# A change to a kernel

A Trainium2 kernel in raw Bass. Each change is traced through the code before it is run; then its result is given, and at the end why.

## The inputs

The reference program's inputs, by name, type and shape:

~~~text
L0_attn_X: float32 [16, 512, 128]
L0_attn_Wq: float32 [128, 128]
L0_attn_bq: float32 [128]
L0_attn_Wk: float32 [128, 128]
L0_attn_bk: float32 [128]
L0_attn_Wv: float32 [128, 128]
L0_attn_bv: float32 [128]
L0_ffn_gate_weight: float32 [8, 128]
L0_ffn_gate_bias: float32 [8]
L0_ffn_up_weights: float32 [8, 64, 128]
L0_ffn_down_weights: float32 [8, 128, 64]
L0_ffn_shared_up_weight: float32 [256, 128]
L0_ffn_shared_down_weight: float32 [128, 256]
~~~

## The kernel

This version passes the check below.

~~~python
from contextlib import ExitStack
import concourse.bass as bass
from concourse import mybir
ALU = mybir.AluOpType
ACT = mybir.ActivationFunctionType
AX = mybir.AxisListType
F32 = mybir.dt.float32
BF16 = mybir.dt.bfloat16
F16 = mybir.dt.float16
I32 = mybir.dt.int32
P = 128
EPS_LN = 1e-5
EPS_TOPK = 1e-20
ROUTED_SCALE = 2.5
MASKED = -1e30
SMALLEST = 1.17549435e-38
EXPONENT_BITS = 0x7F800000
WEIGHT_FLOOR = 1e-18
UNIT_FLOOR = 1e-30
RMAX = bass.bass_isa.ReduceOp.max
HI, LO = 0, 1
def layer_program(nc, X, XT, Wq, Wk, WvT, bq, bk, bv, gateT, gate_bias, up, down, out):
    SEQ, T, E = X.shape
    NT = T // P
    NB = up.shape[1]
    NX = gateT.shape[1]
    SH = NB - 4
    GROUP = NX // 2
    SCALE = float(E) ** -0.5
    S_AT = [sum(T - P * i for i in range(j)) for j in range(NT + 1)]
    with ExitStack() as ctx:
        def sb(name, shape, dt=F32):
            return ctx.enter_context(nc.sbuf_tensor(name, shape, dt))
        def pb(name, cols=512):
            return ctx.enter_context(nc.psum_tensor(name, [P, cols], F32))
        def sem(name):
            return ctx.enter_context(nc.semaphore(name))
        def row(vector):
            return vector.rearrange("(a n) -> a n", a=1)
        def column(vector):
            return vector.rearrange("(p a) -> p a", a=1)
        def tokens(tensor, k):
            return tensor[bass.ds(k, 1)].rearrange("a (t p) e -> p (a t) e", p=P)
        wq_sb, wk_sb = sb("wq_sb", [P, E]), sb("wk_sb", [P, E])
        wvr = sb("wvr", [P, E + 1])
        bq_sb, bk_sb = sb("bq_sb", [P, 1]), sb("bk_sb", [P, 1])
        bq_wide = sb("bq_wide", [P, P])
        bvr = sb("bvr", [P, E + 1])
        m_sb = sb("m_sb", [P, E])
        c_sb = sb("c_sb", [P, 1])
        gate_sb = sb("gate_sb", [P, NX])
        gbias = sb("gbias", [P, NX])
        up_sb = sb("up_sb", [P, NB, P])
        down_sb = sb("down_sb", [P, NB, E])
        gate_parts = sb("gate_parts", [P, 2, NX], F16)
        up_parts = sb("up_parts", [P, 2, NB, P], F16)
        down_parts = sb("down_parts", [P, 2, NB, E], F16)
        largest, largest_all = sb("largest", [P, 3]), sb("largest_all", [P, 3])
        floor2, over2 = sb("floor2", [P, 3]), sb("over2", [P, 3])
        neg_gate_unit, up_unit2, ffn_unit = sb("neg_gate_unit", [P, 1]), sb("up_unit2", [P, 1]), sb("ffn_unit", [P, 1])
        ident = sb("ident", [P, P])
        ident16, mask16 = sb("ident16", [P, P], BF16), sb("mask16", [P, P], BF16)
        ident_half = sb("ident_half", [P, P], F16)
        tie = sb("tie", [P, NX, NX])
        minus_half, eps_ln = sb("minus_half", [P, NT]), sb("eps_ln", [P, NT])
        weight_floor = sb("weight_floor", [P, 1])
        x_sb = [sb(f"x_sb{i}", [P, NT, E]) for i in range(2)]
        xT = [sb(f"xT{i}", [P, T]) for i in range(2)]
        wT = sb("wT", [P, T])
        v_sb = sb("v_sb", [P, NT, E + 1])
        vn = sb("vn", [P, NT, E])
        probsT = sb("probsT", [P, S_AT[NT]])
        neg_max, shift = sb("neg_max", [P, NT]), sb("shift", [P, NT])
        prob_sum, prob_inv = sb("prob_sum", [P, NT]), sb("prob_inv", [P, NT])
        y_sb = sb("y_sb", [P, NT, E])
        x1 = [sb(f"x1_{i}", [P, NT, E]) for i in range(4)]
        x1_parts = sb("x1_parts", [P, 2, NT, E], F16)
        x1T = [sb(f"x1T{i}", [P, 2, T], F16) for i in range(2)]
        z_sb = sb("z_sb", [P, NT, E])
        z_out = [sb(f"z_out{i}", [P, NT, E]) for i in range(2)]
        stats = [sb(f"stats{i}", [P, NT, 6]) for i in range(2)]
        mean_var = [sb(f"mean_var{i}", [P, NT, 2]) for i in range(2)]
        var_eps = [sb(f"var_eps{i}", [P, NT]) for i in range(2)]
        rstd = [sb(f"rstd{i}", [P, NT]) for i in range(2)]
        exp_neg = sb("exp_neg", [P, NT, NX])
        one_plus = sb("one_plus", [P, NT, NX])
        score = sb("score", [P, NT, NX])
        biased = sb("biased", [P, NT, NX])
        pair_sum = sb("pair_sum", [P, 2 * NT, 6])
        group_score = sb("group_score", [P, NT, 2])
        group_mask = sb("group_mask", [P, NT, 2])
        masked = sb("masked", [P, NT, NX])
        diff = sb("diff", [P, NT, NX, NX])
        ahead = sb("ahead", [P, NT, NX, NX])
        rank = sb("rank", [P, NT, NX])
        chosen = sb("chosen", [P, NT, NX])
        weight_sum, weight_den, weight_inv = sb("weight_sum", [P, NT]), sb("weight_den", [P, NT]), sb("weight_inv", [P, NT])
        weight = sb("weight", [P, NT, NX])
        log_weight, root_guess = sb("log_weight", [P, NT, NX]), sb("root_guess", [P, NT, NX])
        guess2, newton = sb("guess2", [P, NT, NX]), sb("newton", [P, NT, NX])
        guess_weight = sb("guess_weight", [P, NT, NX])
        root, root_wide = sb("root", [P, NT, NX]), sb("root_wide", [P, NT * NX, P // NX])
        rootT = sb("rootT", [P, T])
        g_sb = [sb(f"g_sb{i}", [P, T]) for i in range(2)]
        r2_sb = [sb(f"r2_sb{i}", [P, T]) for i in range(2)]
        r2 = [sb(f"r2_{i}", [P, 2, T], F16) for i in range(3)]
        bank_a, bank_b = pb("bank_a"), pb("bank_b")
        bank_s = [pb("bank_s0"), pb("bank_s1")]
        bank_o, bank_y = pb("bank_o"), pb("bank_y")
        bank_h = [pb("bank_h0"), pb("bank_h1")]
        scores_in, values_in, experts_in = sem("scores_in"), sem("values_in"), sem("experts_in")
        x_in = [sem(f"x_in{i}") for i in range(2)]
        xT_in = [sem(f"xT_in{i}") for i in range(2)]
        stored = [sem(f"stored{i}") for i in range(2)]
        parts_set, parts_hi, largest_set = sem("parts_set"), sem("parts_hi"), sem("largest_set")
        pool_const, bq_spread, setup_made, setup_kept = sem("pool_const"), sem("bq_spread"), sem("setup_made"), sem("setup_kept")
        w_made, w_kept = sem("w_made"), sem("w_kept")
        v_made, v_kept, v_scaled = sem("v_made"), sem("v_kept"), sem("v_scaled")
        s_made, max_set, shift_set = sem("s_made"), sem("max_set"), sem("shift_set")
        exp_done, inv_set, o_made = sem("exp_done"), sem("inv_set"), sem("o_made")
        y_set, y_bn = sem("y_set"), sem("y_bn")
        y_stats, y_scale, x1_set = sem("y_stats"), sem("y_scale"), sem("x1_set")
        x1_hi, x1_lo = sem("x1_hi"), sem("x1_lo")
        x1T_made, x1T_kept = sem("x1T_made"), sem("x1T_kept")
        logits_made, exp_neg_set = sem("logits_made"), sem("exp_neg_set")
        route, inverted, weight_set = sem("route"), sem("inverted"), sem("weight_set")
        log_set, guess_set, root_set = sem("log_set"), sem("guess_set"), sem("root_set")
        root_spread = sem("root_spread")
        rootT_made, rootT_kept = sem("rootT_made"), sem("rootT_kept")
        relu_set, g_set = sem("relu_set"), sem("g_set")
        h_made, down_done = sem("h_made"), sem("down_done")
        r2_hi, r2_lo = sem("r2_hi"), sem("r2_lo")
        z_sum, z_bn = sem("z_sum"), sem("z_bn")
        z_stats, z_scale, z_set = sem("z_stats"), sem("z_scale"), sem("z_set")
        GATE_PARTS, PARTS = 9, 11
        ROUTE = 13
        PRODUCTS = ((HI, HI), (LO, HI), (HI, LO))
        def after(eng, signal, per, k, n):
            count = k * per + n
            if not isinstance(count, int) or count > 0:
                eng.wait_ge(signal, count)
        def after_alone(eng, signal, per, k, n):
            count = k * per + n
            if not isinstance(count, int):
                count = eng.lower_val(count)
            if not isinstance(count, int) or count > 0:
                eng.wait_ge(pool_const, 9)
                eng.wait_ge(signal, count)
        def after_gated(eng, c, b):
            if 0 <= b < SH:
                after(eng, relu_set, SH, c, b + 1)
            elif b >= SH:
                after(eng, g_set, NB - SH, c, b - SH + 1)
            elif b < 0:
                after(eng, g_set, NB - SH, c, b + 1)
        def is_step(k, n):
            return isinstance(k, int) and k == n
        def run(eng, step):
            for k in range(4):
                step(k, k % 4, k // 2, "ABCD"[:k + 1])
            with eng.Fori(1, SEQ // 4) as turn:
                for n in range(4):
                    step(turn * 4 + n, n, turn * 2 + n // 2, "ABCD")
            for n, k in enumerate(range(SEQ, SEQ + 3)):
                step(k, k % 4, k // 2, "ABCD"[n + 1:])
        block = ctx.enter_context(nc.Block())
        @block.sync
        def _(sp):
            sp.dma_start(wq_sb[:], Wq).then_inc(scores_in, 16)
            sp.dma_start(wk_sb[:], Wk).then_inc(scores_in, 16)
            sp.dma_start(bk_sb[:], column(bk)).then_inc(scores_in, 16)
            sp.dma_start(bq_sb[:], column(bq)).then_inc(scores_in, 16)
            sp.dma_start(xT[0][:], XT[0]).then_inc(xT_in[0], 16)
            sp.dma_start(wvr[:, 0:E], WvT).then_inc(values_in, 16)
            sp.dma_start(bvr[:, 0:E], row(bv).to_broadcast([P, E])).then_inc(values_in, 16)
            sp.dma_start(gate_sb[:], gateT).then_inc(experts_in, 16)
            sp.dma_start(up_sb[:], up).then_inc(experts_in, 16)
            sp.dma_start(down_sb[:], down).then_inc(experts_in, 16)
            sp.dma_start(gbias[:], row(gate_bias).to_broadcast([P, NX])).then_inc(experts_in, 16)
            sp.dma_start(xT[1][:], XT[1]).then_inc(xT_in[1], 16)
            sp.dma_start(x_sb[0][:], tokens(X, 0)).then_inc(x_in[0], 16)
            sp.dma_start(x_sb[1][:], tokens(X, 1)).then_inc(x_in[1], 16)
            def load(k, par):
                after(sp, s_made, NT, k - 2, NT)
                after(sp, v_made, 2, k - 2, 2)
                sp.dma_start(xT[par][:], XT[bass.ds(k, 1)].rearrange("a p t -> (a p) t")).then_inc(xT_in[par], 16)
                after(sp, y_set, 1, k - 2, 1)
                sp.dma_start(x_sb[par][:], tokens(X, k)).then_inc(x_in[par], 16)
            def store(k, par):
                after(sp, z_set, 1, k, 1)
                sp.dma_start(tokens(out, k), z_out[par][:]).then_inc(stored[par], 16)
            def step(k, par, loads=True, stores=True):
                if stores:
                    store(k - 3, 1 - par)
                if loads:
                    load(k + 2, par)
            for k in range(4):
                step(k, k % 2, stores=k >= 3)
            with sp.Fori(2, SEQ // 2 - 1) as turn:
                step(turn * 2, 0)
                step(turn * 2 + 1, 1)
            for k in range(SEQ - 2, SEQ + 3):
                step(k, k % 2, loads=False)
            for par in range(2):
                sp.wait_ge(stored[par], 16 * (SEQ // 2 + 1))
        @block.gpsimd
        def _(pool):
            pool.memset(ident[:], 0.0).then_inc(pool_const, 1)
            pool.memset(mask16[:], 0.0).then_inc(pool_const, 1)
            pool.memset(tie[:], SMALLEST).then_inc(pool_const, 1)
            pool.memset(minus_half[:], -0.5)
            pool.memset(z_out[0][:, 0, 0:1], 0.0).then_inc(stored[0], 16)
            pool.memset(z_out[1][:, 0, 0:1], 0.0).then_inc(stored[1], 16)
            pool.memset(eps_ln[:], EPS_LN).then_inc(pool_const, 1)
            pool.wait_ge(pool_const, 4)
            pool.affine_select(out=ident[:], in_=ident[:], compare_op=ALU.not_equal, fill=1.0, base=0,
                               pattern=[[-1, P]], channel_multiplier=1).then_inc(pool_const, 1)
            pool.affine_select(out=mask16[:], in_=mask16[:], compare_op=ALU.is_ge, fill=MASKED, base=0,
                               pattern=[[1, P]], channel_multiplier=-1).then_inc(pool_const, 1)
            pool.affine_select(out=tie[:], in_=tie[:], compare_op=ALU.is_ge, fill=0.0, base=0,
                               pattern=[[-1, NX], [1, NX]], channel_multiplier=0).then_inc(pool_const, 1)
            pool.wait_ge(pool_const, 7)
            pool.tensor_copy(ident_half[:], ident[:]).then_inc(pool_const, 1)
            pool.tensor_copy(ident16[:], ident[:]).then_inc(pool_const, 1)
            pool.wait_ge(largest_set, 1)
            pool.partition_all_reduce(largest_all[:], largest[:], P, RMAX).then_inc(largest_set, 1)
            def low_part(c, b):
                after(pool, r2_hi, NB, c, b + 1)
                pool.tensor_tensor(r2[b % 3][:, LO], r2_sb[b % 2][:], r2[b % 3][:, HI], ALU.subtract).then_inc(r2_lo, 1)
            def rank_differences(m):
                after(pool, route, ROUTE, m, 7)
                pool.tensor_tensor(diff[:], masked[:].unsqueeze(2).to_broadcast([P, NT, NX, NX]),
                                   masked[:].unsqueeze(3).to_broadcast([P, NT, NX, NX]), ALU.subtract).then_inc(route, 1)
            def routing_weight(m):
                after(pool, inverted, 1, m, 1)
                after(pool, root_set, 4, m, -3)
                pool.tensor_tensor(weight[:], chosen[:], weight_inv[:].unsqueeze(2).to_broadcast([P, NT, NX]), ALU.mult)\
                    .then_inc(weight_set, 1)
            def root_of_weight(c):
                after(pool, guess_set, 1, c, 1)
                after(pool, root_spread, 1, c, 0)
                pool.tensor_tensor(guess_weight[:], root_guess[:], weight[:], ALU.mult).then_inc(root_set, 1)
                after(pool, root_set, 4, c, 1)
                pool.tensor_tensor(guess2[:], guess_weight[:], root_guess[:], ALU.mult).then_inc(root_set, 1)
                after_alone(pool, root_set, 4, c, 2)
                pool.tensor_scalar(newton[:], guess2[:], -0.5, 1.5, ALU.mult, ALU.add).then_inc(root_set, 1)
                after(pool, root_set, 4, c, 3)
                pool.tensor_tensor(root[:], newton[:], guess_weight[:], ALU.mult).then_inc(root_set, 1)
            def token_scale(k, n, scale_set, per):
                pool.tensor_tensor(var_eps[n][:], mean_var[n][:, :, 1], eps_ln[:], ALU.add).then_inc(scale_set, 1)
                after(pool, scale_set, per, k, 1)
                pool.tensor_tensor(rstd[n][:], var_eps[n][:], minus_half[:], ALU.pow).then_inc(scale_set, 1)
            def step(k, turn4, half_k, stages):
                A, B, C, D = (x in stages for x in "ABCD")
                m, c, d, par = k - 1, k - 2, k - 3, turn4 % 2
                if C:
                    routing_weight(c)
                    root_of_weight(c)
                    low_part(c, 0)
                if B:
                    after(pool, x1_hi, 1, m, 1)
                    pool.tensor_tensor(x1_parts[:, LO], x1[(turn4 - 1) % 4][:], x1_parts[:, HI], ALU.subtract)\
                        .then_inc(x1_lo, 1)
                if C:
                    low_part(c, 1)
                    low_part(c, 2)
                if A:
                    after(pool, inv_set, 1, k, 1)
                    after(pool, v_kept, 2, k, 2)
                    after(pool, o_made, 1, k, 0)
                    pool.tensor_tensor(vn[:], v_sb[:, :, 0:E], prob_inv[:].unsqueeze(2).to_broadcast([P, NT, E]), ALU.mult)\
                        .then_inc(v_scaled, 1)
                if D:
                    after(pool, z_stats, 1, d, 1)
                    after(pool, z_set, 1, d, 0)
                    token_scale(d, 1, z_scale, 2)
                if C:
                    low_part(c, 3)
                    low_part(c, 4)
                if B:
                    rank_differences(m)
                if C:
                    low_part(c, 5)
                if A:
                    after(pool, y_stats, 1, k, 1)
                    after(pool, x1_set, 1, k, 0)
                    token_scale(k, 0, y_scale, 2)
            run(pool, step)
        @block.scalar
        def _(act):
            act.preload_act_table_set("natural_log_exp_and_others")
            act.wait_ge(setup_made, 1)
            act.mul(m_sb[:], bank_a[:, 0:E], SCALE).then_inc(setup_kept, 1)
            act.wait_ge(setup_made, 2)
            act.mul(c_sb[:], bank_b[:, 0:1], SCALE)
            act.mul(wvr[:, E:E + 1], bank_b[:, 1:2], SCALE)
            act.mul(bvr[:, E:E + 1], bank_b[:, 2:3], SCALE).then_inc(setup_kept, 1)
            act.wait_ge(setup_kept, 2)
            def high_parts():
                act.wait_ge(parts_set, GATE_PARTS)
                act.mul(up_parts[:, HI], up_sb[:], over2[:, 1:2]).then_inc(parts_hi, 1)
                act.mul(down_parts[:, HI], down_sb[:], over2[:, 2:3]).then_inc(parts_hi, 1)
            def exponentials(k, j):
                n = T - P * j
                after(act, shift_set, NT, k, j + 1)
                after(act, o_made, 1, k, 0)
                act.activation(probsT[:, S_AT[j]:S_AT[j] + n], bank_s[j % 2][:, 0:n], ACT.Exp,
                               bias=shift[:, j:j + 1], accum_out=prob_sum[:, j:j + 1]).then_inc(exp_done, 1)
            def shared_relu(c, b):
                after(act, h_made, NB, c, b + 1)
                after(act, r2_hi, NB, c, b - 1)
                act.activation(g_sb[b % 2][:], bank_h[b % 2][:], ACT.Relu).then_inc(relu_set, 1)
            def square(c, b):
                after_gated(act, c, b)
                after(act, r2_lo, NB, c, b - 1)
                after(act, down_done, NB, c, b - 2)
                act.activation(r2_sb[b % 2][:], g_sb[b % 2][:], ACT.Square)
                act.activation(r2[b % 3][:, HI], g_sb[b % 2][:], ACT.Square).then_inc(r2_hi, 1)
            def step(k, turn4, half_k, stages):
                A, B, C, D = (x in stages for x in "ABCD")
                m, c, d, par = k - 1, k - 2, k - 3, turn4 % 2
                if D:
                    square(d, 3)
                if C:
                    after(act, logits_made, 1, c, 1)
                    after(act, weight_set, 1, c, 0)
                    act.activation(exp_neg[:], bank_b[:, 0:NT * NX].rearrange("p (t e) -> p t e", e=NX), ACT.Exp,
                                   scale=neg_gate_unit[:, 0:1]).then_inc(exp_neg_set, 1)
                if D:
                    square(d, 4)
                if A:
                    if is_step(k, 1):
                        high_parts()
                    after(act, w_made, 1, k, 1)
                    act.activation(wT[:], bank_a[:], ACT.Identity, bias=c_sb[:, 0:1]).then_inc(w_kept, 1)
                if D:
                    square(d, 5)
                if C:
                    shared_relu(c, 0)
                    square(c, 0)
                    shared_relu(c, 1)
                if A:
                    exponentials(k, 0)
                if C:
                    after(act, weight_set, 1, c, 1)
                    act.activation(log_weight[:], weight[:], ACT.Ln, bias=weight_floor[:, 0:1]).then_inc(log_set, 1)
                    after(act, log_set, 1, c, 1)
                    after(act, root_set, 4, c, 0)
                    act.activation(root_guess[:], log_weight[:], ACT.Exp, scale=-0.5).then_inc(guess_set, 1)
                if A:
                    exponentials(k, 1)
                if C:
                    square(c, 1)
                    after(act, root_set, 4, c, 4)
                    after(act, rootT_made, 1, c, 0)
                    act.copy(root_wide[:], root[:].rearrange("p t e -> p (t e)").unsqueeze(2)
                             .to_broadcast([P, NT * NX, P // NX])).then_inc(root_spread, 1)
                if B:
                    after(act, x1_set, 1, m, 1)
                    after(act, x1T_made, 1, m, 0)
                    act.copy(x1_parts[:, HI], x1[(turn4 - 1) % 4][:]).then_inc(x1_hi, 1)
                if C:
                    after(act, rootT_made, 1, c, 1)
                    after(act, g_set, NB - SH, c, 0)
                    act.copy(rootT[:], bank_b[:]).then_inc(rootT_kept, 1)
                if A:
                    exponentials(k, 2)
                    exponentials(k, 3)
                if C:
                    square(c, 2)
                if B:
                    after(act, x1T_made, 1, m, 1)
                    after(act, h_made, NB, c, 0)
                    act.copy(x1T[1 - par][:].rearrange("p a t -> p (a t)"), bank_o[:].bitcast(F16)).then_inc(x1T_kept, 1)
            run(act, step)
        @block.vector
        def _(dve):
            dve.memset(weight_floor[:], WEIGHT_FLOOR)
            dve.wait_ge(scores_in, 16 * 4)
            dve.tensor_copy(bq_wide[:], bq_sb[:, 0:1].to_broadcast([P, P])).then_inc(bq_spread, 1)
            dve.wait_ge(experts_in, 16 * 4)
            for n, w in enumerate((gate_sb, up_sb, down_sb)):
                flat = w[:] if n == 0 else w[:].rearrange("p b c -> p (b c)")
                last = dve.tensor_reduce(largest[:, n:n + 1], flat, AX.X, ALU.max, apply_absolute_value=True)
            last.then_inc(largest_set, 1)
            dve.wait_ge(setup_kept, 2)
            dve.wait_ge(values_in, 16 * 2)
            dve.wait_ge(pool_const, 9)
            parts = [0]
            def prepared(instruction):
                parts[0] += 1
                instruction.then_inc(parts_set, 1)
                dve.wait_ge(parts_set, parts[0])
            def low_of(n, w, halves):
                prepared(dve.scalar_tensor_tensor(out=halves[:, LO], in0=w[:], scalar=over2[:, n:n + 1], in1=halves[:, HI],
                                                  op0=ALU.mult, op1=ALU.subtract))
            def split_gate():
                dve.wait_ge(largest_set, 2)
                prepared(dve.tensor_scalar(largest[:], largest_all[:], UNIT_FLOOR, None, ALU.max))
                prepared(dve.tensor_scalar(floor2[:].bitcast(I32), largest[:].bitcast(I32), EXPONENT_BITS, None, ALU.bitwise_and))
                prepared(dve.reciprocal(over2[:], floor2[:]))
                prepared(dve.tensor_scalar(over2[:], over2[:], 0.5, None, ALU.mult))
                prepared(dve.tensor_scalar(neg_gate_unit[:], floor2[:, 0:1], -2.0, None, ALU.mult))
                prepared(dve.tensor_tensor(up_unit2[:], floor2[:, 1:2], floor2[:, 1:2], ALU.mult))
                prepared(dve.scalar_tensor_tensor(out=ffn_unit[:], in0=up_unit2[:], scalar=8.0, in1=floor2[:, 2:3],
                                                  op0=ALU.mult, op1=ALU.mult))
                prepared(dve.tensor_scalar(gate_parts[:, HI], gate_sb[:], over2[:, 0:1], None, ALU.mult))
                low_of(0, gate_sb, gate_parts)
                assert parts[0] == GATE_PARTS
            def split_experts():
                dve.wait_ge(parts_hi, 2)
                low_of(1, up_sb, up_parts)
                low_of(2, down_sb, down_parts)
                assert parts[0] == PARTS
            fours = biased[:].rearrange("p t (g i) -> p (t g) i", i=GROUP)
            fours_mask = group_mask[:].rearrange("p t g -> p (t g)").unsqueeze(2).to_broadcast([P, 2 * NT, GROUP])
            def route_link(m, n):
                after(dve, route, ROUTE, m, n)
                if n == 0:
                    after(dve, exp_neg_set, 1, m, 1)
                    last = dve.tensor_scalar(one_plus[:], exp_neg[:], 1.0, None, ALU.add)
                elif n == 1:
                    last = dve.reciprocal(score[:], one_plus[:])
                elif n == 2:
                    last = dve.tensor_tensor(biased[:], score[:], gbias[:].unsqueeze(1).to_broadcast([P, NT, NX]), ALU.add)
                elif n == 3:
                    dve.tensor_tensor(pair_sum[:, :, 0:3], fours[:, :, 0:3], fours[:, :, 1:4], ALU.add)
                    dve.tensor_tensor(pair_sum[:, :, 3:5], fours[:, :, 0:2], fours[:, :, 2:4], ALU.add)
                    last = dve.tensor_tensor(pair_sum[:, :, 5], fours[:, :, 0], fours[:, :, 3], ALU.add)
                elif n == 4:
                    last = dve.tensor_reduce(group_score[:].rearrange("p t g -> p (t g)"), pair_sum[:], AX.X, ALU.max)
                elif n == 5:
                    dve.tensor_tensor(group_mask[:, :, 0], group_score[:, :, 0], group_score[:, :, 1], ALU.is_ge)
                    last = dve.tensor_tensor(group_mask[:, :, 1], group_score[:, :, 0], group_score[:, :, 1], ALU.is_lt)
                elif n == 6:
                    last = dve.tensor_tensor(masked[:].rearrange("p t (g i) -> p (t g) i", i=GROUP), fours, fours_mask, ALU.mult)
                elif n == 8:
                    last = dve.tensor_tensor(ahead[:].rearrange("p t e j -> p t (e j)"), diff[:].rearrange("p t e j -> p t (e j)"),
                                             tie[:].rearrange("p e j -> p (e j)").unsqueeze(1).to_broadcast([P, NT, NX * NX]),
                                             ALU.is_ge)
                elif n == 9:
                    last = dve.tensor_reduce(rank[:], ahead[:], AX.X, ALU.add)
                elif n == 10:
                    last = dve.scalar_tensor_tensor(out=chosen[:], in0=rank[:], scalar=2.0, in1=score[:], op0=ALU.is_lt,
                                                    op1=ALU.mult)
                elif n == 11:
                    last = dve.tensor_reduce(weight_sum[:], chosen[:], AX.X, ALU.add)
                elif n == 12:
                    last = dve.tensor_scalar(weight_den[:], weight_sum[:], EPS_TOPK, 1.0 / ROUTED_SCALE, ALU.add, ALU.mult)
                last.then_inc(route, 1)
            def route_end(m):
                after(dve, route, ROUTE, m, ROUTE)
                after(dve, weight_set, 1, m, 0)
                dve.reciprocal(weight_inv[:], weight_den[:]).then_inc(inverted, 1)
            def gated(c, b):
                after(dve, h_made, NB, c, b + 1)
                after(dve, r2_hi, NB, c, b - 1)
                after(dve, rootT_kept, 1, c, 1)
                dve.scalar_tensor_tensor(out=g_sb[b % 2][:], in0=bank_h[b % 2][:], scalar=0.0, in1=rootT[:],
                                         op0=ALU.max, op1=ALU.mult).then_inc(g_set, 1)
            def values(k, n, bank):
                after(dve, v_made, 2, k, n + 1)
                after(dve, v_scaled, 1, k, 0)
                dve.tensor_tensor(v_sb[:, 2 * n:2 * n + 2, :], bank[:, 0:2 * (E + 1)].rearrange("p (t e) -> p t e", t=2),
                                  bvr[:].unsqueeze(1).to_broadcast([P, 2, E + 1]), ALU.add).then_inc(v_kept, 1)
            def key_max(k, j):
                after(dve, s_made, NT, k, j + 1)
                dve.reduce_max(neg_max[:, j:j + 1], bank_s[j % 2][:, 0:T - P * j], AX.X, negate=True).then_inc(max_set, 1)
            def key_shift(k, j):
                after(dve, max_set, NT, k, j + 1)
                after(dve, v_kept, 2, k, j // 2 + 1)
                dve.tensor_scalar(shift[:, j:j + 1], neg_max[:, j:j + 1], v_sb[:, j, E:E + 1], v_sb[:, j, E:E + 1],
                                  ALU.subtract, ALU.add).then_inc(shift_set, 1)
            def token_sums(seq, src, n, summed, bn):
                after(dve, summed, 1, seq, 1)
                for t in range(NT):
                    last = dve.bn_stats(stats[n][:, t, :], src[:, t, :])
                last.then_inc(bn, 1)
            def token_stats(seq, n, bn, done):
                after_alone(dve, bn, 1, seq, 1)
                for t in range(NT):
                    last = dve.bn_aggr(mean_var[n][:, t, :], stats[n][:, t, :])
                last.then_inc(done, 1)
            def normalise(seq, src, n, dst, scale_set, done):
                after(dve, z_sum, 1, seq, -2)
                after(dve, scale_set, 2, seq, 2)
                for t in range(NT):
                    last = dve.tensor_scalar(dst[:, t, :], src[:, t, :], mean_var[n][:, t, 0:1], rstd[n][:, t:t + 1],
                                             ALU.subtract, ALU.mult)
                last.then_inc(done, 1)
            def step(k, turn4, half_k, stages):
                A, B, C, D = (x in stages for x in "ABCD")
                m, c, d, par = k - 1, k - 2, k - 3, turn4 % 2
                if C:
                    route_link(c, 6)
                if B:
                    token_sums(m, y_sb, 0, y_set, y_bn)
                if C:
                    route_link(c, 8)
                if B:
                    token_stats(m, 0, y_bn, y_stats)
                if C:
                    route_link(c, 9)
                if A:
                    values(k, 0, bank_a)
                if C:
                    route_link(c, 10)
                if A:
                    key_max(k, 0)
                if C:
                    route_link(c, 11)
                if A:
                    key_shift(k, 0)
                if C:
                    route_link(c, 12)
                    route_end(c)
                if A:
                    key_max(k, 1)
                    key_shift(k, 1)
                if B:
                    normalise(m, y_sb, 0, x1[(turn4 - 1) % 4], y_scale, x1_set)
                if A:
                    values(k, 1, bank_b)
                    key_max(k, 2)
                if D:
                    after(dve, down_done, NB, d, NB)
                    after(dve, z_set, 1, d, 0)
                    dve.scalar_tensor_tensor(out=z_sb[:].rearrange("p t e -> p (t e)"), in0=bank_y[:], scalar=ffn_unit[:, 0:1],
                                             in1=x1[(turn4 - 3) % 4][:].rearrange("p t e -> p (t e)"), op0=ALU.mult,
                                             op1=ALU.add).then_inc(z_sum, 1)
                if A:
                    key_shift(k, 2)
                    key_max(k, 3)
                    key_shift(k, 3)
                if C:
                    gated(c, 2)
                if D:
                    token_sums(d, z_sb, 1, z_sum, z_bn)
                if C:
                    gated(c, 3)
                if A:
                    after(dve, exp_done, NT, k, NT)
                    dve.reciprocal(prob_inv[:], prob_sum[:]).then_inc(inv_set, 1)
                    if is_step(k, 0):
                        split_gate()
                    if is_step(k, 1):
                        split_experts()
                if D:
                    token_stats(d, 1, z_bn, z_stats)
                if C:
                    gated(c, 4)
                    gated(c, 5)
                if B:
                    route_link(m, 0)
                    route_link(m, 1)
                    route_link(m, 2)
                    route_link(m, 3)
                    route_link(m, 4)
                    route_link(m, 5)
                if D:
                    after(dve, z_scale, 2, d, 2)
                    after(dve, stored[1 - par], 16, half_k - 2 + par, 16)
                    for t in range(NT):
                        last = dve.tensor_scalar(z_out[1 - par][:, t, :], z_sb[:, t, :], mean_var[1][:, t, 0:1], rstd[1][:, t:t + 1],
                                                 ALU.subtract, ALU.mult)
                    last.then_inc(z_set, 1)
                if A:
                    after(dve, o_made, 1, k, 1)
                    after(dve, x_in[par], 16, half_k, 16)
                    after(dve, x1_set, 1, k, 0)
                    dve.tensor_tensor(y_sb[:].rearrange("p t e -> p (t e)"), bank_o[:],
                                      x_sb[par][:].rearrange("p t e -> p (t e)"), ALU.add).then_inc(y_set, 1)
            run(dve, step)
        @block.tensor
        def _(pe):
            pe.wait_ge(scores_in, 16 * 4)
            pe.matmul(bank_a[:, 0:E], wk_sb[:], wq_sb[:], start=True, stop=True).then_inc(setup_made, 1)
            pe.wait_ge(bq_spread, 1)
            pe.matmul(bank_b[:, 0:1], wq_sb[:], bk_sb[:], start=True, stop=True)
            pe.matmul(bank_b[:, 1:2], wk_sb[:], bq_sb[:], start=True, stop=True)
            pe.matmul(bank_b[:, 2:3], bq_wide[:], bk_sb[:], start=True, stop=True).then_inc(setup_made, 1)
            pe.wait_ge(setup_kept, 1)
            def keep_warm():
                for _ in range(20):
                    pe.matmul(bank_y[:, 0:P], ident16[:], mask16[:], start=True, stop=True)
            def up_block(c, par, b):
                after_gated(pe, c, b - 2)
                for n, (w, x) in enumerate(PRODUCTS):
                    last = pe.matmul(bank_h[b % 2][:], up_parts[:, w, b], x1T[par][:, x], start=(n == 0), stop=(n == 2))
                last.then_inc(h_made, 1)
            def down_block(c, b):
                after(pe, r2_lo, NB, c, b + 1)
                if b == 0:
                    after(pe, z_sum, 1, c, 0)
                for t in range(NT):
                    for n, (w, r) in enumerate(PRODUCTS):
                        last = pe.matmul(bank_y[:, t * E:(t + 1) * E], r2[b % 3][:, r, t * P:(t + 1) * P],
                                         down_parts[:, w, b], start=(b == 0 and t == 0 and n == 0),
                                         stop=(b == NB - 1 and n == 2), skip_group_check=True)
                last.then_inc(down_done, 1)
            def values(k, par, n, bank):
                for t in range(2):
                    tile = 2 * n + t
                    last = pe.matmul(bank[:, t * (E + 1):(t + 1) * (E + 1)], xT[par][:, tile * P:(tile + 1) * P], wvr[:],
                                     start=True, stop=True)
                last.then_inc(v_made, 1)
            def scores(k, par, j):
                n = T - P * j
                after(pe, w_kept, 1, k, 1)
                after(pe, exp_done, NT, k, j - 1)
                pe.matmul(bank_s[j % 2][:, 0:n], wT[:, j * P:(j + 1) * P], xT[par][:, j * P:T], start=True, stop=False,
                          skip_group_check=True)
                pe.matmul(bank_s[j % 2][:, 0:P], ident16[:], mask16[:], start=False, stop=True,
                          skip_group_check=True).then_inc(s_made, 1)
            def step(k, turn4, half_k, stages):
                A, B, C, D = (x in stages for x in "ABCD")
                m, c, d, par = k - 1, k - 2, k - 3, turn4 % 2
                if A:
                    after(pe, xT_in[par], 16, half_k, 16)
                    after(pe, v_kept, 2, k, -1)
                    pe.matmul(bank_a[:], m_sb[:], xT[par][:], start=True, stop=True).then_inc(w_made, 1)
                if B:
                    after(pe, v_scaled, 1, m, 1)
                    after(pe, exp_done, NT, m, NT)
                    after(pe, x1T_kept, 1, m, 0)
                    for t in range(NT):
                        for j in range(t + 1):
                            at = S_AT[j] + (t - j) * P
                            last = pe.matmul(bank_o[:, t * E:(t + 1) * E], probsT[:, at:at + P], vn[:, j, :],
                                             start=(j == 0), stop=(j == t))
                    last.then_inc(o_made, 1)
                if C:
                    if is_step(k, 2):
                        pe.wait_ge(parts_set, PARTS)
                    up_block(c, par, 0)
                if A:
                    if is_step(k, 0):
                        pe.wait_ge(setup_kept, 2)
                        pe.wait_ge(values_in, 16 * 2)
                        pe.wait_ge(pool_const, 9)
                    after(pe, w_kept, 1, k, 1)
                    values(k, par, 0, bank_a)
                    scores(k, par, 0)
                if D:
                    down_block(d, 3)
                if C:
                    up_block(c, par, 1)
                if A:
                    scores(k, par, 1)
                if D:
                    down_block(d, 4)
                if C:
                    up_block(c, par, 2)
                if A:
                    after(pe, exp_neg_set, 1, k, -1)
                    values(k, par, 1, bank_b)
                    scores(k, par, 2)
                if D:
                    down_block(d, 5)
                if C:
                    up_block(c, par, 3)
                if A:
                    scores(k, par, 3)
                if C:
                    after(pe, root_spread, 1, c, 1)
                    if A:
                        after(pe, v_kept, 2, k, 2)
                    for t in range(NT):
                        last = pe.transpose(bank_b[:, t * P:(t + 1) * P],
                                            root_wide[:, t * NX:(t + 1) * NX].rearrange("p e c -> p (e c)"), ident[:])
                    last.then_inc(rootT_made, 1)
                    down_block(c, 0)
                if B:
                    if is_step(k, 1):
                        keep_warm()
                    after(pe, x1_lo, 1, m, 1)
                    after(pe, y_set, 1, m, 1)
                    for x in (HI, LO):
                        for t in range(NT):
                            at = x * T + t * P
                            last = pe.transpose(bank_o[:].bitcast(F16)[:, at:at + P], x1_parts[:, x, t, :], ident_half[:])
                    last.then_inc(x1T_made, 1)
                if C:
                    up_block(c, par, 4)
                    down_block(c, 1)
                    up_block(c, par, 5)
                if B:
                    if is_step(k, 1):
                        pe.wait_ge(parts_set, GATE_PARTS)
                    after(pe, rootT_kept, 1, c, 1)
                    if is_step(k, 1):
                        after(pe, v_kept, 2, k, 2)
                    after(pe, x1T_kept, 1, m, 1)
                    for t in range(NT):
                        for n, (w, x) in enumerate(PRODUCTS):
                            last = pe.matmul(bank_b[:, t * NX:(t + 1) * NX], x1T[1 - par][:, x, t * P:(t + 1) * P],
                                             gate_parts[:, w], start=(n == 0), stop=(n == 2))
                    last.then_inc(logits_made, 1)
                if C:
                    down_block(c, 2)
            run(pe, step)
def kernel(**inputs):
    import numpy as np
    import concourse.bacc as bacc
    from concourse.bass_utils import run_bass_kernel_spmd
    a = {name: np.asarray(value) for name, value in inputs.items()}
    X = a["L0_attn_X"]
    seq, t, e = X.shape
    routed_up, routed_down = a["L0_ffn_up_weights"], a["L0_ffn_down_weights"]
    nx, width, h = routed_up.shape
    share = P // nx
    shared_up, shared_down = a["L0_ffn_shared_up_weight"], a["L0_ffn_shared_down_weight"]
    up = np.concatenate([
        shared_up.reshape(-1, P, h).transpose(2, 0, 1),
        routed_up.reshape(nx, width // share, share, h).transpose(3, 1, 0, 2).reshape(h, width // share, P)], 1)
    down = np.concatenate([
        shared_down.reshape(h, -1, P).transpose(2, 1, 0),
        routed_down.reshape(nx, h, width // share, share).transpose(0, 3, 2, 1).reshape(P, width // share, h)], 1)
    arrays = {
        "X": X, "XT": X.transpose(0, 2, 1), "Wq": a["L0_attn_Wq"], "Wk": a["L0_attn_Wk"], "WvT": a["L0_attn_Wv"].T,
        "bq": a["L0_attn_bq"], "bk": a["L0_attn_bk"], "bv": a["L0_attn_bv"], "gateT": a["L0_ffn_gate_weight"].T,
        "gate_bias": a["L0_ffn_gate_bias"], "up": up, "down": down,
    }
    arrays = {name: np.ascontiguousarray(value) for name, value in arrays.items()}
    nc = bacc.Bacc("TRN2", target_bir_lowering=False, num_devices=1)
    args = {name: nc.dram_tensor(name, value.shape, F32, kind="ExternalInput").ap() for name, value in arrays.items()}
    args["out"] = nc.dram_tensor("out", X.shape, F32, kind="ExternalOutput").ap()
    layer_program(nc, **args)
    return run_bass_kernel_spmd(nc, [arrays], core_ids=[0]).results[0]["out"]
~~~

## The check

Each version is built for the chip and then run in the instruction-level simulator with its race detector on. The run must end, and the outputs must be finite and agree with the reference within bounds. A version can fail by a data race, a semaphore race, a deadlock, NaN or inf, wrong values, a read of memory that it has not written, or a refusal by the build. The simulator fills memory that was never written with NaN and refuses most reads of bytes that still belong to an earlier tile.

## Change 1, to the kernel above

~~~diff
--- before.py
+++ after.py
@@ -99,7 +99,7 @@
         log_weight, root_guess = sb("log_weight", [P, NT, NX]), sb("root_guess", [P, NT, NX])
         guess2, newton = sb("guess2", [P, NT, NX]), sb("newton", [P, NT, NX])
         guess_weight = sb("guess_weight", [P, NT, NX])
-        root, root_wide = sb("root", [P, NT, NX]), sb("root_wide", [P, NT * NX, P // NX])
+        root = sb("root", [P, NT, NX])
         rootT = sb("rootT", [P, T])
         g_sb = [sb(f"g_sb{i}", [P, T]) for i in range(2)]
         r2_sb = [sb(f"r2_sb{i}", [P, T]) for i in range(2)]
@@ -125,7 +125,6 @@
         logits_made, exp_neg_set = sem("logits_made"), sem("exp_neg_set")
         route, inverted, weight_set = sem("route"), sem("inverted"), sem("weight_set")
         log_set, guess_set, root_set = sem("log_set"), sem("guess_set"), sem("root_set")
-        root_spread = sem("root_spread")
         rootT_made, rootT_kept = sem("rootT_made"), sem("rootT_kept")
         relu_set, g_set = sem("relu_set"), sem("g_set")
         h_made, down_done = sem("h_made"), sem("down_done")
@@ -238,7 +237,7 @@
                     .then_inc(weight_set, 1)
             def root_of_weight(c):
                 after(pool, guess_set, 1, c, 1)
-                after(pool, root_spread, 1, c, 0)
+                after(pool, rootT_made, 1, c, 0)
                 pool.tensor_tensor(guess_weight[:], root_guess[:], weight[:], ALU.mult).then_inc(root_set, 1)
                 after(pool, root_set, 4, c, 1)
                 pool.tensor_tensor(guess2[:], guess_weight[:], root_guess[:], ALU.mult).then_inc(root_set, 1)
@@ -351,10 +350,6 @@
                     exponentials(k, 1)
                 if C:
                     square(c, 1)
-                    after(act, root_set, 4, c, 4)
-                    after(act, rootT_made, 1, c, 0)
-                    act.copy(root_wide[:], root[:].rearrange("p t e -> p (t e)").unsqueeze(2)
-                             .to_broadcast([P, NT * NX, P // NX])).then_inc(root_spread, 1)
                 if B:
                     after(act, x1_set, 1, m, 1)
                     after(act, x1T_made, 1, m, 0)
@@ -662,12 +657,12 @@
                 if A:
                     scores(k, par, 3)
                 if C:
-                    after(pe, root_spread, 1, c, 1)
+                    after(pe, root_set, 4, c, 4)
                     if A:
                         after(pe, v_kept, 2, k, 2)
                     for t in range(NT):
                         last = pe.transpose(bank_b[:, t * P:(t + 1) * P],
-                                            root_wide[:, t * NX:(t + 1) * NX].rearrange("p e c -> p (e c)"), ident[:])
+                                            root[:, t].unsqueeze(2).to_broadcast([P, NX, P // NX]), ident[:])
                     last.then_inc(rootT_made, 1)
                     down_block(c, 0)
                 if B:
~~~

### Trace

1. The diff, hunk by hunk.
- Buffers: `root_wide` (4·8·16 fp32, 2 KiB per partition) goes; `root` stays.
- Semaphores: `root_spread` goes.
- Pool, `root_of_weight`: the wait `root_spread >= c` becomes `rootT_made >= c`.
- ACT: the copy into `root_wide` goes, with its waits `root_set >= 4c+4` and `rootT_made >= c`, and its increment.
- PE: the wait `root_spread >= c+1` becomes `root_set >= 4c+4`. The transpose's input becomes `root[:, t].unsqueeze(2).to_broadcast([P, NX, P // NX])`, and its output is still `bank_b`.

2. Do any uses of the removed names remain? `root_spread` occurred at its declaration, the pool wait, the ACT increment and the PE wait. All four are changed. `root_wide` occurred at its declaration, the copy and the transpose, and all three are changed. No dangling name is left.

3. Shapes. `fours[:, :, 0:3]`, `1:4` and six pair sums give GROUP = 4, so NX = 8 and P // NX = 16. The `bank_y` and `bank_o` views make NT·E = 512, with T = 512 and NT = 4, so E = 128. `root[:, t]` is [128, 8] fp32 with unit step. The broadcast is [128, 8, 16] with steps (1, 0), 128 elements per partition. Old column e·16+c held `root[p, t, e]`; the new pattern enumerates e outer and c inner, which gives the same value at the same index. After the transpose, partition e·16+c of `bank_b[:, t*P:(t+1)*P]` holds the token's root for expert e, as before.

4. Is a step of zero legal as a TensorE operand? The Trainium skill's SBUF page says an operand is a start address and step/count pairs in a 4-D layout, with partitions from dim 0. Here dim 0 steps one row of `root` over 128 partitions, and the later dims are (1, 8) and (0, 16). They stay inside the partition. Starts are multiples of 32 bytes, hence fp32 aligned. The identity is fp32, the input fp32 and the output fp32, so no dtype changes. The stationary column count is 128, which fits. The repeated element is a source, never a destination.

5. Could the builder insist on a two-dimensional input for `transpose`? The old code flattened `"p e c -> p (e c)"`, and the new one passes three dims, since steps (1, 0) cannot merge. Every other PE operand here is two-dimensional, so no printed line demonstrates this form, and the Trainium skill does not state such a builder rule. The hardware layout has room for it, and nothing printed refuses it. This remains a residual uncertainty rather than a finding.

6. Read after write of `root`. Pool increments `root_set` four times per c: `guess_weight`, `guess2`, `newton`, `root`. The fourth carries its own `.then_inc(root_set, 1)`, so 4c+4 means `root` for c has completed. For c = 0 PE waits for 4; for c = 5 it waits for 24; for c = SEQ-1 it waits for 4·SEQ. The 4(c+1)+1 increment cannot appear before PE has read, as step 7 shows, and monotone `>=` waits are unaffected in any case. All increments of `root_set` come from pool.

7. Write after read of `root`. Pool waits `rootT_made >= c` before the first product for c, and writes `root` after that. `rootT_made` is incremented by the last of four transposes, and MATMULs complete in program order by the skill's TensorE page, so a count of c means all reads of `root` for c-1 are over. At c = 0 the count is zero and the wait is skipped, with nothing earlier to protect. At c = 1 it waits for 1.

8. Does the new pool wait close a cycle? Pool first waits `guess_set >= c+1`. ACT issues that exponential in step k = c+2, after step k-1's `after(act, rootT_made, 1, c, 1)`, which for its own c-1 means `rootT_made >= c`. So the new wait is already satisfied whenever the previous one is.

9. Does PE's wait close a cycle? At k = 2, c = 0, pool's chain needs `weight_set` and `guess_set`. `weight_set` needs DVE links 6 and 8 to 12, Pool's `rank_differences` between 6 and 8, and `route_end`, the DVE links interleaved with `values(k,0)`, `key_max(k,0)` and `key_shift(k,0)`. Their PE producers, `values(k,par,0,bank_a)` and `scores(k,par,0)`, precede the transposes. ACT needs `exponentials(k,0)` before the Ln, and its shift comes from those same lines. PE's `scores(k,par,3)` needs `exp_done >= 4k+2`, so `exponentials(k,1)`, issued by ACT right after `root_guess` with no wait on the transpose. The old path needed `square(c,1)` as well, so the new one depends on less.

10. What did the removed ACT stop order besides the copy?
- `bank_b`: the transposes overwrite logits read by `exp_neg`. With A present, PE waited `exp_neg_set >= k-1` before `values(k,par,1,bank_b)` and then `v_kept >= 2k+2`. At k = SEQ and SEQ+1 there is no A. There `root_set >= 4c+4` follows from `weight_set`, `inverted`, the route links and `exp_neg_set >= c+1`. The read is therefore finished.
- `rootT` copy of c-1 from `bank_b`: the logits matmul in the previous step already waited `rootT_kept`.

11. Same-engine hazards on ACT. `log_weight` for c+1 is written after `root_guess` for c has read it. The old wait for `root_set` 4c+4 implied that. Now `weight_set >= c+2` is needed first, and `routing_weight(c+1)` waits `root_set >= 4c+1`, whose product waited `guess_set >= c+1`. Ordered. `root_guess` for c+1 still waits `root_set >= 4c+4` through `after(act, root_set, 4, c, 0)`.

12. Neighbours. `square(c, 1)` is now followed by the B copy, with its own waits on `x1_set` and `x1T_made`. The `rootT` copy keeps `rootT_made >= c+1` and `g_set >= 4c`. `x1T`, `g_sb`, `r2` and `bank_o` have explicit waits that never named `root_spread`. The loop's counts remain affine expressions of `turn`, like the others on these queues.

13. Weighing. No race, cycle, stale read or changed value was found. The riskiest new access is PE's direct read of `root`; `after(pe, root_set, 4, c, 4)` closes its RAW side and pool's `rootT_made` wait its WAR side. What remains is the builder's acceptance of a three-dimensional broadcast input to `transpose`, the likeliest failure if there is one. The forecast is a pass.

Verdict before the run: it passes the check (chance of passing: 75 in 100).

### Result

The version was refused by the build.

~~~text
AssertionError: matmul: the stationary operand (lhsT) lowers to [[32, 128], [1, 8], [0, 16]], which must be a [K, M] pattern with exactly one free dimension (got 3 dims including the partition dim); slice or rearrange lhsT so its free dims merge (the compiler back end: "RHS AP can only have one free dimension")
  line 569, in layer_program: @block.tensor
  line 696, in _: run(pe, step)
  line 159, in run: step(k, k % 4, k // 2, "ABCD"[:k + 1])
  line 664, in step: last = pe.transpose(bank_b[:, t * P:(t + 1) * P],
~~~

## Trying a fix

Step 5 left the builder's rule open; the message settles it. The transpose's input is the stationary operand. `root[:, t].unsqueeze(2).to_broadcast([P, NX, P // NX])` lowers to `[32, 128]`, a partition step of NT·NX = 32 elements, then `[1, 8]` and `[0, 16]`. Merging those two would need an outer step of 0·16 = 0, but it is 1, so two free dims remain where one is allowed. The change's PE line set this off. The repair must supply 128 adjacent columns without ACT's copy or `root_spread`. Pool's last product can write them itself: its inputs may be broadcast, as in `rank_differences`, and its `root_set` increment already guards PE. The other stationary operands printed have one free dim.

~~~diff
--- before.py
+++ after.py
@@ -100,5 +100,5 @@
         guess2, newton = sb("guess2", [P, NT, NX]), sb("newton", [P, NT, NX])
         guess_weight = sb("guess_weight", [P, NT, NX])
-        root = sb("root", [P, NT, NX])
+        root = sb("root", [P, NT * NX, P // NX])
         rootT = sb("rootT", [P, T])
         g_sb = [sb(f"g_sb{i}", [P, T]) for i in range(2)]
@@ -245,5 +245,8 @@
                 pool.tensor_scalar(newton[:], guess2[:], -0.5, 1.5, ALU.mult, ALU.add).then_inc(root_set, 1)
                 after(pool, root_set, 4, c, 3)
-                pool.tensor_tensor(root[:], newton[:], guess_weight[:], ALU.mult).then_inc(root_set, 1)
+                pool.tensor_tensor(root[:], newton[:].rearrange("p t e -> p (t e)").unsqueeze(2)
+                                   .to_broadcast([P, NT * NX, P // NX]),
+                                   guess_weight[:].rearrange("p t e -> p (t e)").unsqueeze(2)
+                                   .to_broadcast([P, NT * NX, P // NX]), ALU.mult).then_inc(root_set, 1)
             def token_scale(k, n, scale_set, per):
                 pool.tensor_tensor(var_eps[n][:], mean_var[n][:, :, 1], eps_ln[:], ALU.add).then_inc(scale_set, 1)
@@ -663,5 +666,5 @@
                     for t in range(NT):
                         last = pe.transpose(bank_b[:, t * P:(t + 1) * P],
-                                            root[:, t].unsqueeze(2).to_broadcast([P, NX, P // NX]), ident[:])
+                                            root[:, t * NX:(t + 1) * NX].rearrange("p e c -> p (e c)"), ident[:])
                     last.then_inc(rootT_made, 1)
                     down_block(c, 0)
~~~

The stationary operand becomes 128 unit-step columns, the form that the passing kernel used, with the same values at the same columns. `root` takes 2 KiB per partition in place of `root_wide`, so the total stays below the original's. The waits on `root_set` and `rootT_made` still order write and read. The remaining risks are Pool's two broadcast inputs, already used in `rank_differences`, and an ordering fault that the refusal hid. Both look small. Chance of passing: 91 in 100.

The patched version passed the check.

The pass confirms that the second free dim was the only obstacle that the check met, and that Pool's broadcast inputs are accepted; the patched version was not run on a chip. The demand for "128 adjacent columns" was stricter than the message, which asks for one free dim and names no step. The patch cures the fault: ACT's copy and `root_spread` stay removed. It gives up the narrow `root` buffer and makes Pool's last product write 512 elements per partition instead of 32. Mending it with ACT's copy would have undone the change.

## Why change 1 failed

The builder lowers a transpose as a matmul whose input is the stationary operand, and that operand may have only one free dimension after merging. The rule comes from the message. Before the change ACT's copy materialised the repeats in `root_wide`, and the flattened slice of it was one contiguous run.

On a chip. The build refuses this version, so no program exists and nothing reaches a chip.

The trace in hindsight. Step 5 met the deciding point and let it go: "The hardware layout has room for it, and nothing printed refuses it." It had already noted that steps (1, 0) cannot merge and that every other PE operand is two-dimensional. Step 13 named this input as the likeliest failure and still forecast a pass, which was wrong.

Step 4 prepared that slip: "a start address and step/count pairs in a 4-D layout" describes what the encoding holds, and the step took it as what a stationary operand may be. A builder may accept less than the encoding holds. The printed hint was strong: the passing code spends an ACT copy to fill `root_wide`, then flattens its slice with `"p e c -> p (e c)"`.

The semaphore work in steps 6 to 11 could not decide a build refusal. The patched version keeps PE's wait for `root_set` and Pool's wait for `rootT_made` where the change put them, and it passed with them.

To carry over. When a change passes a view with several free dims, broadcast or not, as a transpose's input or as the stationary operand of a matmul without `perf_mode=DoubleRow`, write out its step/count pairs and check that the free dims merge into one; a zero-step inner dim behind a unit-step outer dim does not.
